# A change to a kernel

A Trainium2 kernel in raw Bass. Each change is traced through the code before it is run; then its result is given, and at the end why.

## The inputs

From the reference program:

~~~python
kernel_name = 'mk_flamingo_gated_d1_seqx_r4_c9df8a'
~~~

The reference program's inputs, by name, type and shape:

~~~text
x: float32 [16, 128, 1024]
ctx_4096: float32 [16, 128, 1024]
g_xattn: float32 [1]
g_ffn: float32 [1]
L0_xattn_Wq: float32 [1024, 1024]
L0_xattn_bq: float32 [1024]
L0_xattn_Wk: float32 [1024, 1024]
L0_xattn_bk: float32 [1024]
L0_xattn_Wv: float32 [1024, 1024]
L0_xattn_bv: float32 [1024]
L0_xattn_interference: float32 [16, 4, 4]
L0_xattn_amp: float32 [1]
L0_xattn_Wo: float32 [1024, 1024]
L0_xattn_bo: float32 [1024]
L0_ffn_W_org: float32 [1024, 1024]
L0_ffn_lora_down: float32 [8, 1024, 64]
L0_ffn_lora_up: float32 [8, 64, 1024]
L0_ffn_lora_keys: float32 [8, 128]
L0_ffn_Wq: float32 [128, 1024]
~~~

## The kernel

This version passes the check below. Parts that the changes do not touch are left out, as marked.

~~~python
from contextlib import ExitStack
import concourse.bass as bass
from concourse import mybir
F32 = mybir.dt.float32
F32R = mybir.dt.float32r
ALU = mybir.AluOpType
ACT = mybir.ActivationFunctionType
AX = mybir.AxisListType
P = 128
EPS = 1e-5
class Job:
    def __init__(self, pe, dve, act=None, reads=0, pe_wait=None, act_wait=None, dve_wait=None,
                 act_pre=None, dve_pre=None, passed=None,
# ... lines 14 to 16 left out
        self.act_pre, self.dve_pre, self.passed, self.alone = act_pre, dve_pre, passed, alone
class Line:
    def __init__(self, banks, filled, scaled, emptied):
        self.banks, self.jobs = banks, []
        self.filled, self.scaled, self.emptied = filled, scaled, emptied
    def add(self, job):
        self.jobs.append(job)
        return len(self.jobs)
    def bank(self, n):
        return self.banks[n % len(self.banks)]
    def last_use(self, i):
        return max(n for n, job in enumerate(self.jobs) if job.pe and n % len(self.banks) == i) + 1
    def wait_filled(self, eng, end):
        eng.wait_ge(self.filled, sum(1 for job in self.jobs[:end] if job.pe))
    def run_tensor(self, pe, start=0, end=None):
        ring = len(self.banks)
        for n, job in list(enumerate(self.jobs))[start:end]:
# ... lines 34 to 40 left out
    def run_scalar(self, act, start=0, end=None):
        for n, job in list(enumerate(self.jobs))[start:end]:
# ... lines 43 to 50 left out
    def run_vector(self, dve, start=0, end=None):
        scaled = sum(1 for job in self.jobs[:start] if job.act)
        for n, job in list(enumerate(self.jobs))[start:end]:
            if job.dve_pre:
                job.dve_pre(dve)
# ... lines 56 to 63 left out
                job.dve(self.bank(n)).then_inc(self.emptied, 1)
            else:
                job.passed(dve).then_inc(self.emptied, 1)
def build(nc, x, ctx_cols, g_xattn, g_ffn, wq_cols, wk, wv, biases, interference, query_mix, amp, wo_rows, bo,
          w_org_rows, down_rows, lora_up, keys_cols, w_key, out):
    NB, S, D = x.shape
    _, NH, NM = interference.shape
    DK = D // (NH * NM)
    HM = NH * NM
    NE, R, _ = lora_up.shape
    NK = w_key.shape[0]
    T = NB * S
    KC = D // P
    GB = 4
    NG = NB // GB
    GT = GB * S
# ... lines 80 to 95 stand in the diff
    with top:
        def sem(name):
            return top.enter_context(nc.semaphore(name))
        def sb(name, shape, dt=F32, stack=top):
            return stack.enter_context(nc.sbuf_tensor(name, shape, dt))
        def arriving(name, rows, before=0):
            with ExitStack() as overlaid:
                if before:
                    sb(f"{name}_before", [P, before], stack=overlaid)
                tile = sb(name, [P, rows, D], stack=overlaid)
            return [tile[:, j, :] for j in range(rows)]
        banks = [top.enter_context(nc.psum_tensor(f"bank{i}", [P, HALF], F32)) for i in range(8)]
        ident = sb("ident", [P, P])
        gates = sb("gates", [P, 2])
        side = sb("side", [P, 2])
        idle, warm = sb("idle", [1, 4]), sb("warm", [1, 1])
        s_const = sem("s_const")
        s_chain = sem("s_chain")
# ... lines 114 to 122 left out
        def three_products(bank_ap, station, moving, chunks):
            last = None
            for i, k in enumerate(chunks):
                (sh, sl), (mh, ml) = station(k), moving(k)
                nc.tensor.matmul(bank_ap, sh, mh, start=(i == 0), stop=False)
                nc.tensor.matmul(bank_ap, sh, ml, start=False, stop=False)
                last = nc.tensor.matmul(bank_ap, sl, mh, start=False, stop=(i == len(chunks) - 1))
            return last
        w0_hi = sb("w0_hi", [P, KC, KC, P], F32R)
        place_b = sb("place_b", [P, KC, D], F32R)
        w0_lo = sb("w0_lo", [P, KC, KC, P], F32R)
        rows_hi, rows_lo = (w[:].rearrange("p c k j -> p c (k j)") for w in (w0_hi, w0_lo))
        bias_mixed = sb("bias_mixed", [P, 2, KC])
        def half_place(place, i, width):
            part = place[:, i * KC // 2:(i + 1) * KC // 2, :]
            return part.rearrange("p a (b c) -> p (a b) c", c=width)
# ... lines 139 to 165 stand in the diff
        mixed_sum, mixed_part = (sb(n, [P, HALF], F32, proj) for n in ("mixed_sum", "mixed_part"))
        pairs = sb("pairs", [P, 4, KC, 2, 2, 2], stack=proj)
        bcol = sb("bcol", [P, 3, KC], stack=proj)
        NRAW = 3
        raw = [sb(f"raw{i}", [P, D], F32, proj) for i in range(NRAW)]
        s_raw = [sem(f"s_raw{i}") for i in range(NRAW)]
        amp_col = sb("amp_col", [P, 1], stack=proj)
        s_pairs, s_qmix = sem("s_pairs"), sem("s_qmix")
        s_qraw = [sem(f"s_qraw{i}") for i in range(KC)]
        s_tin = [sem(f"s_tin{i}") for i in range(2)]
        s_third, s_fourth = sem("s_third"), sem("s_fourth")
        jrow = sb("jrow", [P, NH, NM], stack=proj)
        graw = sb("graw", [P, 2], stack=proj)
        group = sb("group", [P, P // NM], stack=proj)
        key_stage = []
        for i in range(2):
            key_stage.append(tuple(sb(f"stage_{n}{i}", [P, GT], F32R, proj) for n in ("hi", "lo")))
        wq_own += [sb(f"wq_own{i}", [P, D], F32, proj) for i in (1, 2)]
        s_in, s_gate, s_bias, s_id, s_g, s_mix, s_spread = (
            sem(n) for n in ("s_in", "s_gate", "s_bias", "s_id", "s_g", "s_mix", "s_spread"))
        flat_out = [v[:].rearrange("p q a d -> p (q a d)") for v in v_out]
# ... lines 187 to 194 left out
        with ExitStack() as st, nc.Block() as block:
            same = sb("same", [P, NM], stack=st)
            @block.sync
            def _(sp):
                with nc.allow_non_contiguous_dma(reason="a few hundred small elements"):
# ... lines 200 to 207 left out
                    for n, (tile, landed) in enumerate(((flat_out[1], s_third), (wq_own[0][:], s_fourth))):
                        sp.dma_start(tile, ctx_cols[2 + n]).then_inc(landed, 16)
# ... lines 210 to 229 left out
        class RawRing:
            def __init__(self, line, plan, tiles, sems, preloaded=0):
                self.line, self.plan, self.tiles, self.sems = line, plan, tiles, sems
                self.uses, self.last, self.preloaded, self.guard = 0, {}, preloaded, {}
            def take(self, src, ahead=0.5):
                slot, n = self.uses % len(self.tiles), self.uses // len(self.tiles) + 1
                free = self.last.get(slot, 0)
                def load(sp):
# ... lines 238 to 241 left out
                    dst = self.tiles[slot][0:src.shape[0], 0:src.shape[-1]]
                    sp.dma_start(dst, src).then_inc(self.sems[slot], 16)
                if self.uses >= self.preloaded:
                    self.plan.append((free - ahead, load))
# ... lines 246 to 249 left out
        def mixed_chunk(line, ring, w, c, w_hi, w_lo, reads=0):
            slot, landed = ring.take(w[c * P:(c + 1) * P, :])
            for half in range(2):
# ... lines 253 to 259 left out
                def ready(pe):
                    landed(pe)
                    pe.wait_ge(s_mix, 2 * (c + 1))
                end = line.add(Job(
                    pe_fn, lambda bank, hi=hi, lo=lo: split_lo(lo, bank[:].rearrange("p (q r) -> p q r", q=4), hi),
                    act=lambda bank, hi=hi: split_hi(hi, bank[:].rearrange("p (q r) -> p q r", q=4)),
                    pe_wait=ready, reads=reads))
            ring.release(slot, end)
            return end
        def split_chunk(line, ring, src, hi, lo, reads=0):
            slot, landed = ring.take(src)
            tile = ring.tiles[slot]
            def free(eng):
                if reads:
                    line.wait_filled(eng, reads)
                landed(eng)
            end = line.add(Job(None, lambda bank: split_lo(lo, tile[:], hi), act=lambda bank: split_hi(hi, tile[:]),
                               act_wait=free, dve_wait=landed))
            ring.release(slot, end)
            return end
        def transpose_jobs(line, tile, wait, hi, lo, sums=None):
            for half in range(2):
# ... lines 282 to 286 left out
                part = slice(4 * half, 4 * half + 4)
# ... lines 288 to 303 left out
        class LayerNorm:
            def __init__(self, tag, stack):
# ... lines 306 to 308 left out
                self.s_stat, self.s_root, self.s_done = (sem(f"s_ln_{n}_{tag}") for n in ("stat", "root", "done"))
            def vector_stages(self, n, tile, landed):
                def first_half(dve):
                    if n:
                        dve.wait_ge(self.s_done, n)
                    landed(dve)
# ... lines 315 to 326 left out
            def vector_steps(self, n, tile, landed):
                def pre(dve):
                    for stage in self.vector_stages(n, tile, landed):
# ... lines 330 to 338 left out
        def run_phase(block, line, plan, stores_end=None, begun=0):
            @block.sync
            def _(sp):
                for _, step in sorted(plan, key=lambda e: e[0]):
# ... lines 343 to 349 left out
            def _(act):
                line.run_scalar(act, begun)
            @block.vector
            def _(dve):
                line.run_vector(dve, begun)
        def new_line(tag, banks=banks):
            return Line(banks, sem(f"s_filled_{tag}"), sem(f"s_scaled_{tag}"), sem(f"s_emptied_{tag}"))
        attend = top.enter_context(ExitStack())
        block = attend.enter_context(nc.Block())
        with proj, ExitStack() as st:
            cT_hi, cT_lo, odd_hi, odd_lo = (
                half_place(place, i, P).rearrange("p (i k) c -> p i k c", i=GB)
                for place in (place_a, place_b) for i in range(2))
            wv_hi, wv_lo = place_b, place_c
            norm = LayerNorm("x", st)
            query_stage = key_stage + [(t[:, 0:GT].bitcast(F32R), t[:, GT:2 * GT].bitcast(F32R)) for t in wq_own[1:]]
# ... lines 366 to 372 stand in the diff
            def x_place(g):
                return (cT_hi, cT_lo) if g % 2 == 0 else (odd_hi, odd_lo)
            t_end, v_end = {}, {}
            def load_input(n):
                slot, free = n % 2, t_end.get(n - 2, 0)
                src = ctx_cols[n] if n < NB else x_t[(n - NB) * P:(n - NB + 1) * P, :]
                if n in (2, 3):
                    tile, third = (flat_out[1], s_third) if n == 2 else (wq_own[0][:], s_fourth)
                    return tile, lambda eng: eng.wait_ge(third, 16)
                use = n // 2 + (n < 2)
                def load(sp):
                    if n - 2 < NB:
                        sp.wait_ge(line.emptied, free)
                    else:
                        line.wait_filled(sp, free)
                    sp.dma_start(tin[slot], src).then_inc(s_tin[slot], 16)
                if n >= 2:
                    plan.append((free - 0.5, load))
                return tin[slot], lambda eng: eng.wait_ge(s_tin[slot], 16 * use)
            def ctx_jobs(b):
                tile, landed = load_input(b)
                for half in range(2):
                    cols = slice(half * HALF, (half + 1) * HALF)
                    part = slice(4 * half, 4 * half + 4)
                    hi = cT_hi[:, b % GB, part, :].rearrange("p a b -> p (a b)")
                    lo = cT_lo[:, b % GB, part, :].rearrange("p a b -> p (a b)")
                    def free(act, half=half):
                        if half == 0 and b >= GB:
                            line.wait_filled(act, v_end[b - GB])
                        landed(act)
                    t_end[b] = line.add(Job(
                        None, lambda bank, lo=lo, hi=hi, cols=cols: split_lo(lo, tile[:, cols], hi),
                        act=lambda bank, hi=hi, cols=cols: split_hi(hi, tile[:, cols]), act_wait=free, dve_wait=landed))
            def x_norm(b, job):
                n = NB + b
                job.dve_pre = norm.vector_steps(b, *load_input(n))
                job.act_pre = norm.scalar_step(b)
            def x_jobs(b):
                hi, lo = x_place(b // GB)
                t_end[NB + b] = transpose_jobs(line, tin[b % 2], norm.done(b), hi[:, b % GB, :, :], lo[:, b % GB, :, :])
# ... lines 413 to 420 left out
            def projection_job(weight_end, input_end, second_half, hi_in, lo_in, bias, scratch, c, g, lo_section):
                queries = scratch is q_rows
# ... lines 423 to 435 left out
                def stage_free(act):
                    if use:
                        act.wait_ge(sems[slot], 96 * use)
                    elif queries and slot < 2:
                        act.wait_ge(s_stage[slot], 48 * NG * KC)
# ... lines 441 to 454 left out
                if queries and g == NG - 1 and c >= KC - LATE - 2:
                    last_stores.append(store)
                else:
                    plan.append((end + 0.6, store))
                return job
            def k_job(g, c):
                last = t_end[g * GB + GB - 1]
                return projection_job(wk_end[c], last - 1, last if c == 0 else 0, cT_hi, cT_lo,
                                      bias_mixed[:, 0, c:c + 1], k_rows, c, g, 2)
            def q_job(g, c):
                last = t_end[NB + g * GB + GB - 1]
                first = (g, c) == (0, 0)
                return projection_job(wq_end[KC - 1], last - first, last if first else 0, *x_place(g), bias_mixed[:, 1, c:c + 1],
                                      q_rows, c, g, 1)
            def v_job(b, half):
# ... lines 470 to 472 left out
                cols = slice(half * HALF, (half + 1) * HALF)
# ... lines 474 to 477 left out
                def empty(bank):
                    def by_head(ap):
                        return ap.rearrange("t (c a d p) -> t c p a d", a=2, d=DK, p=4)
                    out = v_out[slot][:].rearrange("t (c p) a d -> t c p a d", p=4)
# ... lines 482 to 486 left out
                def stage_free(dve):
                    if use:
                        dve.wait_ge(s_vst[slot], 16 * use)
                job = Job(pe_fn, empty, reads=max(t_end[b], wv_end[4 * half + 3]), dve_wait=stage_free)
                end = v_end[b] = line.add(job)
                def store(sp):
                    sp.wait_ge(line.emptied, end)
                    width = PAIRS * 32
                    sp.dma_start(v_pad[b * P:(b + 1) * P, half * width:(half + 1) * width],
                                 v_out[slot][:].rearrange("p q a d -> p (q a d)")).then_inc(s_vst[slot], 16)
                plan.append((end + 0.6, store))
                return job
            spread = flat_out[0].rearrange("p (c j) -> p c j", c=KC)
            def bias_columns():
# ... lines 501 to 504 left out
                def ready(pe):
# ... lines 506 to 511 left out
                return line.add(Job(columns, take_columns, pe_wait=ready))
# ... lines 513 to 534 left out
            line.jobs[0].dve_pre = lambda dve: [mix_chunk(dve, c) for c in range(1, KC)]
            for c in range(KC):
# ... lines 537 to 547 left out
                if c == 0:
                    job.dve_pre = lambda dve: [link(dve.memset(v[:], 1.0)) for v in v_out]
# ... lines 550 to 555 left out
            def load_query(n, free, at):
# ... lines 557 to 559 left out
                plan.append((at, load))
            for n in range(3):
                load_query(n, lambda sp: None, len(line.jobs) - 8 + n)
# ... lines 563 to 565 left out
            load_query(6, lambda sp: line.wait_filled(sp, wv_end[KC - 1]), len(line.jobs) + 3.5)
# ... lines 567 to 579 left out
            def _(pool):
# ... lines 581 to 595 left out
                for n in range(KC):
                    pool.wait_ge(s_qraw[n], 16)
                    for half in range(2):
                        cols = query_tiles[n][:, half * HALF:(half + 1) * HALF]
                        old = cols.rearrange("p (c a d h x) -> p c a d h x", c=4, a=2, d=DK, h=2)
                        for m in range(4):
                            dst = mixed_part if m else mixed_sum
                            new = dst[:].rearrange("p (c a d h x) -> p c a d h x", c=4, a=2, d=DK, h=2)
# ... lines 604 to 612 left out
                    mixed_at.append(steps)
            for g in range(NG):
                for b in range(g * GB, (g + 1) * GB):
                    if b % GB or g == 0:
                        v_job(b, 0)
                    if g + 1 < NG:
# ... lines 619 to 622 left out
                    if xb + 1 < GB:
# ... lines 624 to 626 left out
                        x_norm(xb, line.jobs[-3])
                        x_jobs(xb)
                    else:
                        x_norm(xb, line.jobs[-1])
# ... lines 631 to 634 left out
                if g + 1 < NG:
# ... lines 636 to 638 left out
                    keys_end = len(line.jobs)
            def wo_chunk(c, previous):
                split_chunk(line, ring, wo_rows[c * P:(c + 1) * P, :], rows_hi[:, c, :], rows_lo[:, c, :], reads=previous)
            def first_rows(eng, o):
                eng.wait_ge(s_stage[o % 2], 48 * NG * KC)
                eng.wait_ge(s_qstage[o % 4], 96 * (o // 4 + 1))
            products_of = []
            for g in range(NG):
                for c in range(KC if g + 1 < NG else KC - LATE):
                    job = q_job(g, c)
                    if g + 1 < NG:
                        if c in (0, 2, 4, 5):
                            x_norm((g + 1) * GB + (0, 2, 4, 5).index(c), job)
                        if c in (1, 3, 5, 6):
                            x_jobs((g + 1) * GB + (1, 3, 5, 6).index(c))
                    else:
# ... lines 655 to 686 stand in the diff
                        job.act_pre = load_early
            run_phase(block, line, plan)
            def projected(eng):
                eng.wait_ge(project_line.emptied, len(project_line.jobs))
                for i in range(2):
                    eng.wait_ge(s_stage[i], 48 * NG * KC)
                    eng.wait_ge(s_vst[i], 16 * NB)
                for i in range(4):
                    eng.wait_ge(s_qstage[i], 24 * NG * KC - 96)
        wo_hi, wo_lo = rows_hi, rows_lo
        dn_hi, dn_lo = (half_place(place_b, i, NE * R) for i in range(2))
        with ExitStack() as overlaid:
            dn_raw = [sb(f"dn_raw{i}", [P, NE * R], F32, overlaid) for i in range(2)]
            bo_row = sb("bo_row", [P, D], F32, overlaid)
        with ExitStack() as overlaid:
            wo_raw = [sb(f"wo_raw{i}", [P, D], F32, overlaid) for i in range(2)]
# ... lines 703 to 705 left out
        s_keys = sem("s_keys")
# ... lines 707 to 709 left out
        s_fstat, s_froot, s_fdone = (sem(f"s_first_{n}") for n in ("stat", "root", "done"))
        def first_measure(dve, n, tile, landed):
            dve.wait_ge(landed, 16)
            dve.bn_stats(first_stats[:, n, 0, :], tile[:, 0:HALF])
            link(dve.bn_stats(first_stats[:, n, 1, :], tile[:, HALF:D]))
            link(dve.bn_aggr(first_mv[:, n, :], first_stats[:, n, :, :]))
        def first_variances(dve, lo, hi):
            dve.tensor_scalar(first_mv[:, lo:hi, 1], first_mv[:, lo:hi, 1], EPS, None, ALU.add).then_inc(s_fstat, 1)
        def first_roots(act, lo, hi, use):
            act.wait_ge(s_fstat, use)
            act.activation(first_root[:, lo:hi], first_mv[:, lo:hi, 1], ACT.Sqrt).then_inc(s_froot, 1)
        def first_invert(dve, lo, hi, use):
            dve.wait_ge(s_froot, use)
            inverse_root(dve, first_mv[:, lo:hi, 1], first_root[:, lo:hi], first_rstd[:, lo:hi], first_tmp[:, lo:hi])
        def first_normalise(dve, n, tile):
            dve.tensor_scalar(tile[:], tile[:], first_mv[:, n, 0:1], first_rstd[:, n:n + 1],
                              ALU.subtract, ALU.mult).then_inc(s_fdone, 1)
        FIRST_ORDER = (2, 0, 1, 3)
        s_raw_d = [sem(f"s_raw_d{i}") for i in range(2)]
# ... lines 729 to 737 stand in the diff
            NS = 6
            part = [sb(f"part{i}", [P, 2, 4, 4], F32, st) for i in range(NS)]
            negmax = [sb(f"negmax{i}", [32, 32], F32, st) for i in range(NS)]
            neg = [sb(f"neg{i}", [64, 32], F32R, st) for i in range(NS)]
            raw_o, raw_s, sums_t, inv = (sb(n, [P, HALF], F32, st) for n in ("raw_o", "raw_s", "sums_t", "inv"))
            rec = sb("rec", [P, HALF // 32, 2], F32, st)
            o_norm = sb("o_norm", [P, HALF], F32, st)
            xb = [sb("xb0", [P, D], F32, st)]
            oT_hi, oT_lo = [], []
            for i in range(2):
                for n, tiles in (("hi", oT_hi), ("lo", oT_lo)):
                    tiles.append(sb(f"oT_{n}{i}", [P, 4, P], F32R, st))
            xb.append(sb("xb1", [P, D], F32, st))
            gated = sb("gated", [P, HALF], F32, st)
            st.close()
            turn = [(len(project_line.jobs) + i) % len(banks) for i in range(len(banks))]
            one_bank, two_bank, v_bank, o_bank = ([banks[i] for i in turn[2 * j:2 * j + 2]] for j in range(4))
            s_first = [sem(f"s_first{i}") for i in range(GB)]
            s_neg = [sem(f"s_neg{i}") for i in range(KQ)]
            s_v = [[sem(f"s_v{i}_{j}") for j in range(2)] for i in range(2)]
            s_xb = [[sem(f"s_xb{i}_{j}") for j in range(2)] for i in range(2)]
            s_x2st = [[sem(f"s_x2st{i}_{j}") for j in range(2)] for i in range(2)]
            s_dn = [sem(f"s_dn{i}") for i in range(2)]
            s_zero = [sem(f"s_zero{i}") for i in range(2)]
            s_wo = [sem(f"s_wo{i}") for i in range(2)]
            s_lproj, s_lhi, s_llo, s_wohi, s_wolo = (sem(n) for n in ("s_lproj", "s_lhi", "s_llo", "s_wohi", "s_wolo"))
            (s_one, s_part, s_fold, s_max, s_nhi, s_nlo, s_two, s_exp, s_pv, s_s0, s_sum, s_o0, s_o, s_turn, s_rec, s_inv,
             s_n, s_ohi, s_olo, s_proj, s_y, s_x2, s_bo, s_bog, s_xbo, s_dhi, s_dlo) = (
                sem(n) for n in ("s_one", "s_part", "s_fold", "s_max", "s_nhi", "s_nlo", "s_two", "s_exp", "s_pv", "s_s0",
                                 "s_sum", "s_o0", "s_o", "s_turn", "s_rec", "s_inv", "s_n", "s_ohi", "s_olo", "s_proj",
                                 "s_y", "s_x2", "s_bo", "s_bog", "s_xbo", "s_dhi", "s_dlo"))
            OCTS, HALVES = NB * NOCT, 2 * NB
# ... lines 770 to 793 left out
            def late_store(eng, s, first):
                for j, e in enumerate(late_end):
                    n = s - e - 2
                    if 0 <= n < 3:
                        eng.wait_ge(s_llo, j + 1)
                        store_rows_of(eng, q_rows, query_stage[j], s_qstage[j], NG - 1, KC - LATE + j, 1, n, first)
# ... lines 800 to 822 left out
            s_arrive = [s_raw_d[1]] + [sem(f"s_arrive{i}") for i in range(1, len(arrive))]
            s_up = [sem(f"s_up{i}") for i in range(LC)]
            s_yin = [sem(f"s_yin{i}") for i in range(2)]
            s_xres = [sem(f"s_xres{i}") for i in range(2)]
            s_ost = [sem(f"s_ost{i}") for i in range(2)]
            s_small, s_smalle = sem("s_small"), sem("s_smalle")
            line, plan = new_line("d", one_bank + two_bank + v_bank + o_bank), []
            ring = RawRing(line, plan, arrive, s_arrive, preloaded=1)
# ... lines 831 to 834 left out
            def attended(sp):
                for i in range(4):
                    sp.wait_ge(s_x2st[i % 2][i // 2], 16 * (NB // 2))
# ... lines 838 to 840 left out
            plan.append((-0.45, attended))
            t_end = {}
            ARRIVAL = [g * GB + i for g in range(NG) for i in ((0, 1, 2, 3) if g % 2 == 0 else (3, 0, 1, 2))]
            OUT_ORDER = [g * GB + i for g in range(NG) for i in ((1, 2, 3, 0) if g % 2 == 0 else (0, 1, 2, 3))]
            def slot_of(b):
                return b % GB + b // GB % 2
            def y_norm(n, job):
# ... lines 848 to 852 left out
                plan.append((free - 0.45, load))
                job.dve_pre = norm.vector_steps(n - GB, yin[slot], lambda dve: dve.wait_ge(s_yin[slot], 16 * (use + 1)))
                job.act_pre = norm.scalar_step(n - GB)
            def y_jobs(n):
                b = ARRIVAL[n]
                at = slot_of(b)
# ... lines 859 to 870 left out
                t_end[b] = transpose_jobs(line, tile, wait, yT_hi[:, at, :, :], yT_lo[:, at, :, :], sums=sums)
# ... lines 872 to 882 left out
            def key_jobs():
                slot, landed = ring.take(w_key)
                def both(pe):
                    landed(pe)
# ... lines 887 to 892 left out
                def last_sums(dve):
                    for half, n in enumerate((t_end[GB - 1] - 2, t_end[GB - 1] - 1)):
                        dve.tensor_reduce(msum[:, 4 * half:4 * half + 4, GB - 1:GB],
                                          line.bank(n)[:].rearrange("p (q s) -> p q s", q=4), AX.X, ALU.add)
                end = line.add(Job(pe_fn, lambda bank: nc.vector.tensor_copy(key_w[:].rearrange("p k e -> p (k e)"),
                                                                             bank[:, 0:KC * NE]),
                                   pe_wait=both, dve_pre=last_sums))
                ring.release(slot, end)
                return end
            def up_chunk(k):
                plan.append((-0.4, lambda sp: sp.dma_start(
                    up_raw[k],
                    lora_up.rearrange("e r o -> (e r) o")[k * P:(k + 1) * P, :]).then_inc(s_up[k], 16)))
                def landed(eng):
                    eng.wait_ge(s_up[k], 16)
                def free(act):
                    act.wait_ge(line.emptied, ring.last[3 + k])
                    landed(act)
                return line.add(Job(
# ... lines 912 to 914 left out
                    act_wait=free, dve_wait=landed))
# ... lines 916 to 948 left out
            def h_job(g, c, coef_end, stage=None):
# ... lines 950 to 953 left out
                def hi_fn(bank):
                    for i in range(GB):
                        tok = slice(i * P, (i + 1) * P)
                        last = nc.scalar.activation(h_hi[:, c, tok], bank[:, tok], ACT.Copy, scale=coefc[:, c, i:i + 1])
                    return last
                def lo_fn(bank):
                    for i in range(GB):
                        tok = slice(i * P, (i + 1) * P)
# ... lines 962 to 969 left out
                if stage is not None:
# ... lines 971 to 973 left out
                    assert (len(line.jobs) + 1 - stage) % len(banks) == 0
# ... lines 975 to 977 left out
            def out_job(n, half, h_end):
                b, slot = OUT_ORDER[n], n % 2
                i, at, cols = b % GB, slot_of(b), slice(half * HALF, (half + 1) * HALF)
                tok = slice(i * P, (i + 1) * P)
                def station(k):
                    if k == KC:
                        nc.tensor.wait_ge(line.emptied, h_end)
                    if k < KC:
                        return yT_hi[:, at, k, :], yT_lo[:, at, k, :]
# ... lines 987 to 998 left out
                if half == 0:
# ... lines 1000 to 1005 left out
                    plan.append((base_end + 0.1 if n < 2 else out_end[n - 2] + 0.8, load))
                else:
# ... lines 1008 to 1011 left out
                    plan.append((end + 0.6, store))
# ... lines 1013 to 1033 left out
            line.jobs[-1].act_pre = first_exponentials
# ... lines 1035 to 1042 left out
            line.jobs[-1].pe_wait = lambda pe: pe.wait_ge(s_y, 2 * NB)
# ... lines 1044 to 1047 left out
            for g in range(NG):
                if g:
                    for c in range(LC):
                        h_end = h_job(g, c, coef_end)
                        carrier = line.jobs[-1]
                for i in range(GB):
                    n, more = g * GB + i, g + 1 < NG
                    if more and n:
                        y_norm(n + GB, carrier)
                        y_jobs(n + GB)
                    carrier = out_job(n, 0, h_end)
                    if more and i == GB - 1:
                        score_end = score_job(g + 1)
                    if n == 0:
                        y_norm(GB, carrier)
                        carrier = out_job(n, 1, h_end)
                        y_jobs(GB)
                        continue
                    out_job(n, 1, h_end)
                    if more and i == GB - 1:
                        coef_end = spread_job(score_end)
            def stores_end(sp):
                for i in range(2):
                    sp.wait_ge(s_ost[i], 16 * (NB // 2))
            @block.sync
# ... lines 1073 to 1087 stand in the diff
                    else:
                        sp.wait_ge(s_wolo, 2 * len(WO_SLOTS))
                    sp.dma_start(dn_raw[n % 2][:], down_rows[n * P:(n + 1) * P, :]).then_inc(s_dn[n % 2], 16)
                def load_first(i):
                    if i < 2:
                        last = max(o for o in range(OCTS) if o % KQ == 2 + i)
                        sp.wait_ge(s_two, 2 * last + 2)
                    if i == 2:
                        sp.wait_ge(s_dlo, KC)
                        for j in range(4):
                            sp.wait_ge(s_x2st[j % 2][j // 2], 2 * 16)
                    if i == 3:
                        sp.wait_ge(s_two, 2 * OCTS)
                    sp.dma_start(first_y[i], x_mid[i * P:(i + 1) * P, :]).then_inc(s_first[i], 16)
                for s in range(SLOTS):
                    if 1 <= s <= OCTS:
                        place_max(s - 1)
                    if s == 0:
                        for o in range(EARLY, AHEAD):
                            load_oct(o)
                    if s + AHEAD == KQ:
                        for o in range(KC):
                            first_rows(sp, o)
                    if s + AHEAD == GB * NOCT // 2:
# ... lines 1112 to 1114 left out
                    if s + AHEAD == NB * NOCT - GB * NOCT:
                        for i in range(4):
                            sp.wait_ge(s_qstage[i], 24 * NG * KC)
                    for i, at in enumerate(WO_SLOTS):
                        if s == (0, 1, at - 2, at - 2, at - 2)[i]:
                            if i == 0:
                                project_line.wait_filled(sp, len(project_line.jobs))
# ... lines 1122 to 1141 left out
            def _(pe):
                def project(h, out, c):
                    b, k, slot = h // 2, 4 * (h % 2) + c, h % 2
                    cols = slice(out * HALF, (out + 1) * HALF)
# ... lines 1146 to 1153 left out
                    hi, lo = oT_hi[slot], oT_lo[slot]
                    pe.matmul(o_bank[out][:], hi[:, c, :], wo_hi[:, k, cols], start=(k == 0), stop=False)
                    pe.matmul(o_bank[out][:], hi[:, c, :], wo_lo[:, k, cols], start=False, stop=False)
                    last = pe.matmul(o_bank[out][:], lo[:, c, :], wo_hi[:, k, cols], start=False, stop=(k == KC - 1))
                    if c == 3:
                        last.then_inc(s_proj, 1)
                def first_pass(o, i):
                    if o < OCTS:
                        slot = o % KQ
                        if i == 0:
                            pe.wait_ge(s_kq[slot], 48 * (o // KQ + 1))
                            if o:
                                pe.wait_ge(s_part, 2 * o - 1)
                        elif o:
                            pe.wait_ge(s_max, o)
                        if o == 0:
# ... lines 1170 to 1176 stand in the diff
                    if 0 <= o < OCTS:
                        pe.wait_ge(s_part, 2 * o + 2)
                        pe.transpose(one_bank[1][0:32, 0:P], part[o % NS][:].rearrange("k a p b -> k (a p b)"),
                                     ident[:]).then_inc(s_fold, 1)
                def second_pass(o):
                    if 0 <= o < OCTS:
# ... lines 1183 to 1189 stand in the diff
                            dst = two_bank[p // 2][:].rearrange("k (a p q) -> k a p q", a=2, p=2)[:, :, p % 2, :]
                            last = pe.matmul(dst, k_in[slot][:, p, :], q_in[slot][:, :, p, :], start=True, stop=True,
                                             skip_group_check=True)
                            if p % 2:
                                last.then_inc(s_two, 1)
                def values(h):
                    b = h // 2
                    pe.wait_ge(s_exp, 8 * h + 8)
                    pe.wait_ge(s_v[b % 2][h % 2], 16 * len(V_LAGS) * (b // 2 + 1))
                    if h:
                        pe.wait_ge(s_o, h)
                    for i in range(4):
                        o = 4 * h + i
                        for a in range(2):
                            for p in range(4):
                                last = pe.matmul(
                                    v_bank[a][32 * p:32 * p + 32, i * P:(i + 1) * P],
                                    v_in[b % 2][:, 4 * (o % NOCT) + p, a, :], probT[o % NPT][:, p // 2, a, p % 2, :],
                                    start=True, stop=True, skip_group_check=True)
                    last.then_inc(s_pv, 1)
                def late_step(j, k):
# ... lines 1211 to 1215 left out
                    (xh, xl) = (x[:, :, k, :] for x in x_place(NG - 1))
# ... lines 1217 to 1245 left out
            def _(act):
# ... lines 1247 to 1251 left out
                def load_v(h, i):
                    b, at = h // 2, h % 2 * D + i * HALF
                    cols = slice(at, at + HALF)
                    act.dma_start(v_place[b % 2][:, cols], v_pad[b * P:(b + 1) * P, cols]).then_inc(s_v[b % 2][h % 2], 16)
                def load_xb(b, out):
                    cols = slice(out * HALF, (out + 1) * HALF)
# ... lines 1258 to 1260 left out
                def store_x2(b, out):
                    cols = slice(out * HALF, (out + 1) * HALF)
# ... lines 1263 to 1268 left out
                for s in range(SLOTS):
# ... lines 1270 to 1272 left out
                    for j, e in enumerate(late_end):
                        if s == e + 1:
                            act.wait_ge(s_lproj, j + 1)
                            act.wait_ge(s_qstage[j], 96 * (2 * NG - 1))
# ... lines 1277 to 1296 left out
                    if s == LAG:
                        for i in range(2):
                            act.wait_ge(s_vst[i], 16 * NB)
                    if s in WO_SLOTS:
                        i = WO_SLOTS.index(s)
                        n = KC - LATE - 1 + i
                        if i == 0:
                            project_line.wait_filled(act, len(project_line.jobs))
# ... lines 1305 to 1307 left out
                    if s in (FIRST_V + 3, FIRST_V + 5, FIRST_V + 9, FIRST_V + 12):
                        done = (FIRST_V + 3, FIRST_V + 5, FIRST_V + 9, FIRST_V + 12).index(s)
                        act.wait_ge(s_qstage[done], 24 * NG * KC)
                    for i, lag in enumerate(V_LAGS):
# ... lines 1312 to 1333 left out
                    for out, lag in enumerate(XB_LAGS):
# ... lines 1335 to 1344 left out
            def _(dve):
                def partial_max(o, i):
                    dve.wait_ge(s_one, 2 * o + i + 1)
                    dve.tensor_reduce(part[o % NS][:, :, 2 * i:2 * i + 2, :].rearrange("k a p b -> k a (p b)"),
                                      one_bank[i][:].rearrange("k (a b t) -> k a b t", a=2, t=32), AX.X, ALU.max,
                                      negate=True, apply_transpose=True).then_inc(s_part, 1)
                dve.wait_ge(project_line.emptied, len(project_line.jobs))
                for s in range(SLOTS):
                    if s < OCTS:
                        at = s % NS
# ... lines 1355 to 1376 left out
                    for j, e in enumerate(late_end):
# ... lines 1378 to 1383 left out
                    if s < OCTS:
                        dve.wait_ge(s_fold, s + 1)
                        if s >= NS:
                            dve.wait_ge(s_nlo, s - NS + 1)
                        dve.tensor_reduce(negmax[at][:], one_bank[1][0:32, 0:P].rearrange("c (i q) -> c q i", i=4), AX.X,
# ... lines 1389 to 1399 left out
                    for n, i in enumerate(FIRST_ORDER):
                        if s == (TAIL - 3 + n if n < 3 else TAIL + 3):
                            first_measure(dve, n, first_y[i], s_first[i])
                    if s == TAIL - 1:
                        first_variances(dve, 0, 3)
                    if s == TAIL:
                        first_invert(dve, 0, 3, 1)
                    if TAIL <= s < TAIL + 3:
                        first_normalise(dve, s - TAIL, first_y[FIRST_ORDER[s - TAIL]])
                    if s == TAIL + 3:
                        first_variances(dve, 3, 4)
                    if s == TAIL + 4:
                        first_invert(dve, 3, 4, 2)
                        first_normalise(dve, 3, first_y[FIRST_ORDER[3]])
                    if s in EARLY_JOBS:
                        line.run_vector(dve, *EARLY_JOBS[s])
            @block.gpsimd
            def _(pool):
# ... lines 1418 to 1423 stand in the diff
                    pool.wait_ge(s_xbo, 2 * b + out + 1)
                    pool.tensor_tensor(xb[b % 2][:, cols], xb[b % 2][:, cols], gated[:], ALU.add).then_inc(s_x2, 1)
                def add_bias(b, out):
                    cols = slice(out * HALF, (out + 1) * HALF)
                    if out == 0:
                        pool.wait_ge(s_bog, 1)
                    pool.wait_ge(s_xb[b % 2][out], 16 * (b // 2 + 1))
                    pool.tensor_tensor(xb[b % 2][:, cols], xb[b % 2][:, cols], bo_row[:, cols], ALU.add).then_inc(s_xbo, 1)
                for s in range(SLOTS):
                    if s < OCTS:
# ... lines 1434 to 1440 stand in the diff
                                           ALU.subtract).then_inc(s_nlo, 1)
                        pool.wait_ge(s_nlo, s + 1)
                    for half in range(2):
                        if s - half in WO_SLOTS:
                            i = WO_SLOTS.index(s - half)
                            n, cols = KC - LATE - 1 + i, slice(half * HALF, (half + 1) * HALF)
                            pool.wait_ge(s_wohi, i + 1)
                            pool.tensor_tensor(wo_lo[:, n, cols], wo_raw[WO_TILES[i]][:, cols],
                                               wo_hi[:, n, cols].bitcast(F32), ALU.subtract).then_inc(s_wolo, 1)
                    h = half_at(s, 5)
                    if h is not None:
                        pool.wait_ge(s_inv, h + 1)
                        pool.wait_ge(s_o, h + 1)
                        if h:
                            pool.wait_ge(s_olo, h)
                        pool.tensor_tensor(o_norm[:], raw_o[:], inv[:], ALU.mult).then_inc(s_n, 1)
# ... lines 1457 to 1470 left out
                    if s == FIRST_V + 4 * (HALVES - 1) + 3:
                        add_bias(NB - 1, 1)
# ... lines 1473 to 1477 left out
        with attend:
            run_phase(block, line, plan, stores_end, begun=10)
def kernel(**inputs):
# ... lines 1481 to 1488 left out
    batches, rows, d = given["x"].shape
    heads, parts, _ = att("interference").shape
    chunks = d // P
    laid = {
        "x": given["x"],
        "ctx_cols": given["ctx_4096"].reshape(batches, rows, chunks, P).transpose(0, 3, 2, 1).reshape(batches, P, d),
# ... lines 1495 to 1513 left out
    for name, laid_out in laid.items():
        a = np.ascontiguousarray(laid_out)
        arrays[f"in_{name}"] = a
        args.append(nc.dram_tensor(f"in_{name}", a.shape, mybir.dt.from_np(a.dtype), kind="ExternalInput").ap())
    args.append(nc.dram_tensor("out_x", given["x"].shape, F32, kind="ExternalOutput").ap())
# ... lines 1519 to 1521 left out
~~~

## The check

Each version is built for the chip and then run in the instruction-level simulator with its race detector on. The run must end, and the outputs must be finite and agree with the reference within bounds. A version can fail by a data race, a semaphore race, a deadlock, NaN or inf, wrong values, a read of memory that it has not written, or a refusal by the build. The simulator fills memory that was never written with NaN and refuses most reads of bytes that still belong to an earlier tile.

## Change 1, to the kernel above

~~~diff
--- before.py
+++ after.py
@@ -80,16 +80,16 @@
     HALF = 512
     LC = NE * R // P
     STACK = 3 * DK
-    KROWS, QROWS = STACK + 2, STACK + 4
-    ROWS = 2 * STACK + 2
+    ROWS = 2 * STACK
+    ALL = ROWS + 2
     OCT = P // DK
     NOCT = HM // OCT
     PAIRS = HM // 2
     assert S == P and OCT == 8 and T % GT == 0
     x_t = x.rearrange("b s d -> (b s) d")
     out_t = out.rearrange("b s d -> (b s) d")
-    k_rows = nc.dram_tensor("k_rows", (NB, NOCT, 2, KROWS, 4 * P), F32, kind="Internal").ap()
-    q_rows = nc.dram_tensor("q_rows", (NB, NOCT, 2, QROWS, 4 * P), F32, kind="Internal").ap()
+    k_rows = nc.dram_tensor("k_rows", (NB, NOCT, 2, STACK, 4 * P), F32, kind="Internal").ap()
+    q_rows = nc.dram_tensor("q_rows", (NB, NOCT, 2, STACK, 4 * P), F32, kind="Internal").ap()
     v_pad = nc.dram_tensor("v_pad", (T, PAIRS * 2 * 32), F32, kind="Internal").ap()
     x_mid = nc.dram_tensor("x_mid", (T, D), F32, kind="Internal").ap()
     top = ExitStack()
@@ -139,27 +139,26 @@
         tin = arriving("tin", 2)
         with ExitStack() as overlaid:
             h_lo = sb("h_lo", [P, LC, GT], F32R, overlaid)
-        first_q = sb("first_q", [ROWS, 2, 4, P], F32R)
-        first_k, second_k = (sb(n, [ROWS, 4, P], F32R) for n in ("first_k", "second_k"))
+        first_q = sb("first_q", [ALL, 2, 4, P], F32R)
+        first_k, second_k = (sb(n, [ALL, 4, P], F32R) for n in ("first_k", "second_k"))
         with ExitStack() as overlaid:
             mix = sb("mix", [P, KC, P], stack=overlaid)
             bv_row = sb("bv_row", [P, D], stack=overlaid)
             v_out = [sb(f"v_out{i}", [P, PAIRS // 2, 2, 32], F32, overlaid) for i in range(2)]
         with ExitStack() as overlaid:
             yin, raw_d = ([sb(f"{n}{i}", [P, D], F32, overlaid)[:] for i in range(2)] for n in ("yin", "raw_d"))
-        early_q = {i: sb(f"early_q{i}", [ROWS, 2, 4, P], F32R) for i in (2, 3, 1)}
-        early_k = {i: sb(f"early_k{i}", [ROWS, 4, P], F32R) for i in (2, 3)}
+        early_q = {i: sb(f"early_q{i}", [ALL, 2, 4, P], F32R) for i in (2, 3, 1)}
+        early_k = {i: sb(f"early_k{i}", [ALL, 4, P], F32R) for i in (2, 3)}
         KQ, EARLY, AHEAD, LATE = 8, 4, 4, 4
         s_kq = [sem(f"s_kq{i}") for i in range(KQ)]
         def load_kq(sp, o, k_tile, q_tile, landed):
             b, c = o // NOCT, o % NOCT
             k_flat = k_rows[b, c].rearrange("a r f -> (a r) f")
             q_flat = q_rows[b, c].rearrange("a r f -> (a r) f")
-            sp.dma_start(k_tile[:].rearrange("r p t -> r (p t)").bitcast(F32), k_flat[0:ROWS, :]).then_inc(landed, 16)
-            sp.dma_start(q_tile[0:KROWS, 0].rearrange("r p t -> r (p t)").bitcast(F32),
-                         q_flat[0:KROWS, :]).then_inc(landed, 16)
-            sp.dma_start(q_tile[STACK:ROWS, 1].rearrange("r p t -> r (p t)").bitcast(F32),
-                         q_flat[KROWS:2 * KROWS, :]).then_inc(landed, 16)
+            sp.dma_start(k_tile[0:ROWS].rearrange("r p t -> r (p t)").bitcast(F32), k_flat).then_inc(landed, 16)
+            for a in range(2):
+                rows = slice(a * STACK, (a + 1) * STACK)
+                sp.dma_start(q_tile[rows, a].rearrange("r p t -> r (p t)").bitcast(F32), q_flat[rows, :]).then_inc(landed, 16)
         proj = ExitStack()
         place_a, place_c = (sb(f"place_{n}", [P, KC, D], F32R, proj) for n in "ac")
         wq_own = [sb("wq_own0", [P, D], F32, proj)]
@@ -366,7 +365,7 @@
             s_stage = [sem(f"s_stage{i}") for i in range(2)]
             s_qstage = [sem(f"s_qstage{i}") for i in range(4)]
             s_vst = [sem(f"s_vst{i}") for i in range(2)]
-            s_cleared, s_even, s_rows = (sem(n) for n in ("s_cleared", "s_even", "s_rows"))
+            s_cleared = sem("s_cleared")
             line, plan = new_line("a"), []
             project_line = line
             ring = RawRing(line, plan, raw, s_raw, preloaded=NRAW)
@@ -655,32 +654,19 @@
                         products_of.append(len(line.jobs))
                         if c:
                             wo_chunk(c - 1, products_of[c - 1])
-                    if (g, c) == (NG - 2, 3):
-                        def even_rows(dve):
-                            for i, value in enumerate((0.0, 1.0)):
-                                dve.wait_ge(s_vst[i], 16 * NB)
-                                dve.memset(v_out[i][:], value).then_inc(s_even, 1)
-                        job.dve_pre = even_rows
-                        def store_rows(sp):
-                            zeros, ones = (v[:].rearrange("p q a d -> p (q a d)") for v in v_out)
-                            q_all = q_rows.rearrange("b c a r f -> (b c) (a r f)")
-                            k_all = k_rows.rearrange("b c a r f -> (b c) (a r f)")
-                            width, at = 4 * P, STACK
-                            sp.wait_ge(s_even, 2)
-                            for i in range(2):
-                                sp.dma_start(q_all[:, (at + 2 * i) * width:(at + 2 * i + 2) * width], zeros).then_inc(s_rows, 16)
-                            sp.dma_start(k_all[:, at * width:(at + 2) * width], ones).then_inc(s_rows, 16)
-                        plan.append((len(line.jobs) + 0.65, store_rows))
                     if (g, c) == (NG - 1, 0):
                         def zero_queries(dve):
                             line.wait_filled(dve, t_end[2 * NB - 1])
-                            dve.wait_ge(s_rows, 3 * 16)
+                            for i in range(2):
+                                dve.wait_ge(s_vst[i], 16 * NB)
                             for q_tile in (first_q, early_q[1], early_q[2], early_q[3]):
                                 dve.memset(q_tile[:].bitcast(F32), 0.0).then_inc(s_cleared, 1)
+                            for k_tile in (first_k, second_k, early_k[2], early_k[3]):
+                                dve.memset(k_tile[ROWS:ALL].bitcast(F32), 1.0).then_inc(s_cleared, 1)
                         job.dve_pre = zero_queries
                     if g == NG - 1:
                         def load_early(act, o=c):
-                            act.wait_ge(s_cleared, EARLY)
+                            act.wait_ge(s_cleared, 2 * EARLY)
                             first_rows(act, o)
                             load_kq(act, o, (first_k, second_k, early_k[2], early_k[3])[o],
                                     early_q[o] if o else first_q, s_kq[o])
@@ -729,9 +715,9 @@
         with ExitStack() as st:
             v_place = [sb(f"v_place{i}", [P, 2 * D], F32, st) for i in range(2)]
             q_in = [first_q] + [early_q[i] for i in range(1, EARLY)] + [
-                sb(f"q_in{i}", [ROWS, 2, 4, P], F32R, st) for i in range(EARLY, KQ)]
+                sb(f"q_in{i}", [ALL, 2, 4, P], F32R, st) for i in range(EARLY, KQ)]
             k_in = [first_k, second_k] + [early_k[i] for i in range(2, EARLY)] + [
-                sb(f"k_in{i}", [ROWS, 4, P], F32R, st) for i in range(EARLY, KQ)]
+                sb(f"k_in{i}", [ALL, 4, P], F32R, st) for i in range(EARLY, KQ)]
             v_in = [v[:].rearrange("p (q a d) -> p q a d", a=2, d=32) for v in v_place]
             NPT = 5
             probT = [sb(f"probT{i}", [P, 2, 2, 2, P], F32, st) for i in range(NPT)]
@@ -1073,15 +1059,17 @@
             def _(sp):
                 def load_oct(o):
                     if o < KQ:
-                        sp.wait_ge(s_zero[o % 2], (o - EARLY) // 2 + 1)
+                        sp.wait_ge(s_zero[o % 2], 2 * ((o - EARLY) // 2 + 1))
                         first_rows(sp, o)
                     else:
                         sp.wait_ge(s_two, 2 * (o - KQ) + 2)
                     load_kq(sp, o, k_in[o % KQ], q_in[o % KQ], s_kq[o % KQ])
                 def place_max(o):
-                    sp.wait_ge(s_nlo, o + 1)
-                    sp.dma_start(q_in[o % KQ][STACK:KROWS].rearrange("r a p (b t) -> r (a p b) t", t=32).bitcast(F32),
-                                 neg[o % NS][:].bitcast(F32)).then_inc(s_neg[o % KQ], 16)
+                    for i, ready in enumerate((s_nhi, s_nlo)):
+                        sp.wait_ge(ready, o + 1)
+                        sp.dma_start(
+                            q_in[o % KQ][ROWS + i:ROWS + i + 1].rearrange("r a p (b t) -> r (a p b) t", t=32).bitcast(F32),
+                            neg[o % NS][32 * i:32 * i + 32].bitcast(F32)).then_inc(s_neg[o % KQ], 16)
                 def load_dn(n):
                     if n >= 2:
                         sp.wait_ge(s_dlo, n - 1)
@@ -1170,7 +1158,7 @@
                             pe.wait_ge(project_line.emptied, project_line.last_use(turn[i]))
                         for p in (2 * i, 2 * i + 1):
                             dst = one_bank[i][:].rearrange("k (a p q) -> k a p q", a=2, p=2)[:, :, p % 2, :]
-                            last = pe.matmul(dst, k_in[slot][:, p, :], q_in[slot][:, :, p, :], start=True, stop=True,
+                            last = pe.matmul(dst, k_in[slot][0:ROWS, p, :], q_in[slot][0:ROWS, :, p, :], start=True, stop=True,
                                              skip_group_check=True)
                         last.then_inc(s_one, 1)
                 def fold(o):
@@ -1183,7 +1171,7 @@
                         slot = o % KQ
                         if o == 0:
                             pe.wait_ge(project_line.emptied, len(project_line.jobs))
-                        pe.wait_ge(s_neg[slot], 16 * (o // KQ + 1))
+                        pe.wait_ge(s_neg[slot], 32 * (o // KQ + 1))
                         for p in range(4):
                             if o and p % 2 == 0:
                                 pe.wait_ge(s_exp, 2 * o - 1 + p // 2)
@@ -1418,6 +1406,9 @@
                 project_line.wait_filled(pool, len(project_line.jobs))
                 for i in range(EARLY, KQ):
                     pool.memset(q_in[i][:].bitcast(F32), 0.0).then_inc(s_zero[i % 2], 1)
+                    pool.wait_ge(s_zero[i % 2], 2 * ((i - EARLY) // 2) + 1)
+                    pool.memset(k_in[i][ROWS:ALL].bitcast(F32), 1.0).then_inc(s_zero[i % 2], 1)
+                    pool.wait_ge(s_zero[i % 2], 2 * ((i - EARLY) // 2) + 2)
                 def add_gated(b, out):
                     cols = slice(out * HALF, (out + 1) * HALF)
                     pool.wait_ge(s_y, 2 * b + out + 1)
@@ -1434,7 +1425,7 @@
                         at = s % NS
                         pool.wait_ge(s_max, s + 1)
                         if s >= NS:
-                            pool.wait_ge(s_neg[(s - NS) % KQ], 16 * ((s - NS) // KQ + 1))
+                            pool.wait_ge(s_neg[(s - NS) % KQ], 32 * ((s - NS) // KQ + 1))
                         pool.tensor_copy(neg[at][0:32], negmax[at][:]).then_inc(s_nhi, 1)
                         pool.wait_ge(s_nhi, s + 1)
                         pool.tensor_tensor(neg[at][32:64], negmax[at][:], neg[at][0:32].bitcast(F32),
~~~

### Trace

1. Hunks in order.
   - Constants: `ROWS = 2 * STACK`, `ALL = ROWS + 2`. DRAM `k_rows` and `q_rows` shrink to STACK rows per half.
   - Tiles `first_q`, `first_k`, `second_k`, `early_q`, `early_k` become ALL high. `load_kq` loads 96 rows of k and two 48-row q blocks.
   - `s_even`, `s_rows`, `even_rows` and `store_rows` go. `zero_queries` waits on `s_vst` and also sets k rows to 1. `load_early` waits for 2 * EARLY.
   - `q_in` and `k_in` 4..7 become ALL high.
   - `load_oct` doubles its `s_zero` target. `place_max` becomes two DMAs, after `s_nhi` and `s_nlo`.
   - The first pass reads rows 0:ROWS, and the second pass waits 32 per use of `s_neg`.
   - The pool sets k rows with waits between, and its `s_neg` wait counts 32.

2. Shapes. `OCT = P // DK` is 8, so DK = 16 and STACK = 48. Old ROWS was 98; new ROWS is 96 and ALL is 98. Every tile keeps 98 partitions and the same bytes per partition (q 2*4*128*4 = 4096, k 2048), so SBUF does not grow. DRAM shrinks.

3. Load layout. `k_flat` is (2*48, 512), matching `k_tile[0:96]` as (96, 512). q: a=0 takes rows 0:48, a=1 takes rows 48:96 of both tile and flat. k stacks half 0 then half 1, so q half a meets only k half a, provided the opposite blocks are zero. `q_tile[0:48,1]` and `[48:96,0]` are zero from the memset and no later DMA touches them. Three DMAs give 48, matching `pe.wait_ge(s_kq[slot], 48 * (o // KQ + 1))`.

4. Bias rows. Before, k rows 48:50 held ones and q rows 48:50 held the negated maximum; now rows 96:98 do. The second pass still uses `k_in[slot][:, p, :]`, all 98 rows, so it adds 1*hi + 1*lo. In the first pass, would a stale maximum from slot use o-8 enter? Its operands are cut to `[0:ROWS]`, so rows 96 and 97 are not read. Both matmul operands have 96 partitions from 0.

5. `place_max`. Destination row 96+i is viewed as 1 x 32 x 32 = 1024 elements; source `neg[32*i:32*i+32]` is 32 x 32. The old form was 2 x 32 x 32 against 64 x 32, so element order is preserved. A DMA may start on partition 97; no engine instruction does.

6. Are hi and lo ready? `tensor_copy(neg[at][0:32])` increments `s_nhi` to s+1, and SP waits for that before the first DMA. The subtraction increments `s_nlo` to s+1 before the second. The pool reads `neg[0:32]` while the DMA reads it, two reads. Reuse at s = 6 waits `s_neg[0]` at 32*(0+1) = 32, both DMAs of oct 0. At s = 14 it looks at oct 8, slot 0, target 64.

7. `s_neg` shared by two DMAs in flight. The Trainium skill's DMA page warns that a partial count can be met by the other DMA. Here each wait asks for the full 32 of a use, and the third DMA on slot 0 (oct 8) comes after `load_oct(8)` on SP, which waits `s_two >= 2`, after PE passed its `s_neg` wait. Could the pool's wait for 32 be mixed with oct 8's increments? Oct 8's placement needs `s_nhi >= 9`, set by the pool after its wait at s = 6. No mixture.

8. WAR on q row 96 of slot 0: second pass of oct 0 reads it and oct 8 writes it. `load_oct(8)` waits `s_two >= 2*0+2` earlier on the same SP stream. The general oct is the same, as load precedes placement by AHEAD + 1 slots.

9. `zero_queries` counts: four q memsets plus four k memsets make 8, and `load_early` waits 2*4 = 8. The partition start is 96 on DVE, two partitions, with F32 bytes and value 1.0. All four k tiles used by `load_early` are covered.

10. Overlays. `tin` (2*4096 = 8192 bytes) closes before `first_q` (4096), `first_k` and `second_k` (2048 each), so the new writes to k tiles land in `tin[1]`. The last reader is the transpose of x tile NB-1; `line.wait_filled(dve, t_end[2 * NB - 1])` stands before them. `mix`, `bv_row`, `v_out0`, `v_out1` (4096 each) lie under `early_q` 2, 3, 1 and then `early_k` 2 and 3. `early_k` and `early_q[1]` therefore replace `v_out`, which store DMAs read. Was that guard lost with `s_rows`? The new loop waits `s_vst[i] >= 16 * NB` for both, the total also used in `projected`.

11. Can that wait hang? All v jobs are added in the loop before the q jobs, and their stores sit at end+0.6 in the plan. The old code waited for the same count even earlier, at (NG-2, 3). ACT blocks in `act_pre` of (NG-1, 0) on 8, while DVE's pre for that job needs only filled input and stores. No cycle.

12. Ordering for the removed block: `s_rows` covered DRAM constant rows that no longer exist. Data rows in DRAM are still guarded by `first_rows` and the `s_qstage` waits. The store code is left out; the printed shapes keep 48 data rows per half.

13. Pool setup, i = 4: q memset makes `s_zero[0]` 1, wait 1; k memset makes 2, wait 2. i = 5 does likewise on `s_zero[1]`. i = 6: values 3 and 4, waits 3 and 4. i = 7 likewise. `load_oct(4)` and (5) want 2, (6) and (7) want 4. No intermediate count satisfies them.

14. New earlier access: the pool writes `k_in` 4..7 after `project_line.wait_filled`, before `first_rows`. `v_place` (16384) plus `q_in` 4..7 (16384) fill 32768 bytes, the size of `place_a`; `k_in` then falls at about 32768 to 40960, inside `place_c`, unless left-out allocations shift it by more than 24 KiB. `place_c` holds projection weights whose PE reads the filled wait covers. The staging tiles with stores in flight lie far beyond.

15. PE visibility of ones: slots 0..3 go DVE, `s_cleared`, ACT load, `s_kq`, PE; slots 4..7 go pool, `s_zero`, SP load, `s_kq`, PE. The rows persist, since later loads write only 0:96.

16. Weighing: counts, shapes, zero blocks and overlays agree. The riskiest new access is the ones memset of `early_k` over `v_out1`, closed by the `s_vst` loop in `zero_queries`; the early pool write to `k_in` rests partly on unseen allocations. The forecast is a pass.

Verdict before the run: it passes the check (chance of passing: 84 in 100).

### Result

The version passed the check. It also gave the right result on a Trainium2 chip.

## Why change 1 passed

A near version failed with a data race:

~~~text
RaceCondition: Serialization hazard (Pool instruction with Q7 core 6 writing SBUF partitions 96-111 then Pool instruction with Q7 core 0 writing SBUF partitions 96-111): the earlier instruction is Pool instruction #192 and engine Pool is only synchronized with Pool instructions through #191 when the current instruction issues; two Q7 cores both reading, or both writing, the same 16 SBUF partitions at the same time can corrupt data and hang the Pool engine (seen on trn2 hardware). Make the Pool engine wait for the earlier instruction's completion before it issues the current one.
Earlier instruction:
[cut]
~~~

From that version to this one:

~~~diff
--- before.py
+++ after.py
@@ -1407,5 +1407,7 @@
                 for i in range(EARLY, KQ):
                     pool.memset(q_in[i][:].bitcast(F32), 0.0).then_inc(s_zero[i % 2], 1)
+                    pool.wait_ge(s_zero[i % 2], 2 * ((i - EARLY) // 2) + 1)
                     pool.memset(k_in[i][ROWS:ALL].bitcast(F32), 1.0).then_inc(s_zero[i % 2], 1)
+                    pool.wait_ge(s_zero[i % 2], 2 * ((i - EARLY) // 2) + 2)
                 def add_gated(b, out):
                     cols = slice(out * HALF, (out + 1) * HALF)
~~~

The tightest place is the Pool setup loop. `pool.memset(q_in[i][:]...)` starts at partition 0 and covers 98 partitions, so its core 6 writes 96-111 (here 96 and 97). `pool.memset(k_in[i][ROWS:ALL]...)` starts at partition 96, so its core 0 serves that same block. The tensors differ, but with the cores counted from each operand's start partition the message's rule forbids two Q7 cores writing the same 16 partitions at once.

`pool.wait_ge(s_zero[i % 2], 2 * ((i - EARLY) // 2) + 1)` holds the k memset until the q memset completes. The wait for `+ 2` holds the next q memset, or later Pool work, until the k memset completes. For `i` of 4 to 7 the waits are 1, 2; 1, 2; 3, 4; 3, 4.

The near version lacks exactly these two waits. Its message, core 6 then core 0 on 96-111 with Pool instruction #192 not yet waited for, names a q memset and the k memset after it: the two versions differ only in these waits. The order core 6 then core 0 fits that pair, not the reverse.

The doubled targets in `load_oct`, 2 and 4, also match two increments per slot.

The trace in hindsight. The forecast was right. The deciding lines were recounted in step 13, and its values 1, 2, 3 and 4 are correct, but it treated the waits only as counts and never said that the two memsets put core 6 and core 0 on partitions 96-111. Step 16 then called the ones memset of `early_k` over `v_out1` the riskiest access; that is a real overlay, closed by the `s_vst` loop, but not the hazard the near run shows. Step 14 rested on a guessed placement of `k_in` in `place_c`, and steps 11 and 12 on left-out store and plan lines; the pass shows no failure there in the simulator, and the chip run gave the right result.

To carry over. When a change adds a Pool instruction whose operand starts at another partition than its Pool neighbours, map the Q7 cores from each operand's start, and look for a completion wait wherever different cores meet the same 16 partitions, even in different tensors.
